# A change to a kernel

A Trainium2 kernel in raw Bass. Each change is traced through the code before it is run; then its result is given, and at the end why.

## The inputs

From the reference program:

~~~python
kernel_name = 'mk_cond_resid_d1_seqx_r2_bb4d94'
~~~

The reference program's inputs, by name, type and shape:

~~~text
x: float32 [64, 128, 512]
fside_16xSxS_0: float32 [16, 128, 128]
cond_64: float32 [64, 64]
mask_BxS_bk0: bool [64, 128]
L0_cond_g_in: float32 [512]
L0_cond_null_attn_bias: float32 [16]
L0_cond_Wq: float32 [512, 1024]
L0_cond_Wkv: float32 [512, 128]
L0_cond_Wo: float32 [1024, 512]
L0_cond_g_out: float32 [512]
~~~

## The kernel

This version passes the check below. Parts that the changes do not touch are left out, as marked.

~~~python
from contextlib import ExitStack
import concourse.bass as bass
from concourse import mybir
F32 = mybir.dt.float32
F32R = mybir.dt.float32r
U8 = mybir.dt.uint8
ALU = mybir.AluOpType
ACT = mybir.ActivationFunctionType
P = 128
B, N, DIM = 64, 128, 512
H, DH = 16, 64
INNER = H * DH
EPS = 1e-5
SCALE = DH ** -0.5
MASKED = 1e38
KT = DIM // P
WP = 4
KX = 2
XT = KT // KX
BY_PE = 2
OT = INNER // P
GB = 2
TOK = GB * N
GROUPS = B // GB
HC = 4
HALF = N // 2
BLK = 32
BOT, TOP = 2 * N, 2 * HALF
WIDE = N + HALF
CB = H // HC
CG = GB * CB
PAIRS = GROUPS // 2
CP = 2 * CG
QT = INNER // P
WBLOCKS = (BOT + TOP) // BLK
PLAN = {"pv": 6, "heads": 6, "out": 7, "stats": 8, "norm": 8, "add": 10}
LAG_T = 2
FRONT = {
    0: [("q", 6, 0), ("q", 7, 0)],
    1: [("kv", 0, 1)],
    2: [("q", 0, 1)],
    4: [("q", 1, 1), ("q", 2, 1)],
    5: [("q", 3, 1), ("q", 4, 1)],
    6: [("q", 5, 1)],
}
PARTS = [("kv", 0)] + [("q", i) for i in range(QT)]
USE = {part: j for j, part in enumerate(PARTS)}
USES = len(PARTS)
WARM = 30
STEP_HEADS, STEP_KV, STEP_STATS, STEP_TURN, STEP_XH, STEP_V, STEP_XN, STEP_XL, STEP_MASK = 2, 2, 3, 3, 3, 3, 5, 7, 7
PLACED = (1, 0, 2, 3)
ITEMS = (
    [(1, 0), (1, 1), (1, 2), (0, 0), (0, 1)],
    [(1, 0), (1, 1), (1, 2), (1, 3), (0, 1)],
)
def attention_block(nc, x, attn_bias, null_kv, mask, g_in, null_bias, wq, wkv, wo, g_out, out):
    x_pairs = x.rearrange("(q r) p d -> q p r d", r=2 * GB)
    out_pairs = out.rearrange("(q r) p d -> q p r d", r=2 * GB)
    mask_pairs = mask.rearrange("(q r) n -> q (r n)", r=2 * GB)
    with ExitStack() as ctx:
        def sb(name, shape, dt=F32):
            return ctx.enter_context(nc.sbuf_tensor(name, shape, dt))
        def psum(name, shape):
            return ctx.enter_context(nc.psum_tensor(name, shape, F32))
        def sem(name):
            return ctx.enter_context(nc.semaphore(name))
        small = sb("small", [P, 64])
        columns = iter(range(64))
        def cols(width, rows=P):
            first = [next(columns) for _ in range(width)][0]
            return small[0:rows, first:first + width]
        ident = sb("ident", [P, P])
        placing = sb("placing", [P, P])
        wq_hi, wq_lo = sb("wq_hi", [P, KT, INNER], F32R), sb("wq_lo", [P, KT, INNER], F32R)
        wkv_hi, wkv_lo = sb("wkv_hi", [P, KT, 2 * DH], F32R), sb("wkv_lo", [P, KT, 2 * DH], F32R)
        wo_hi, wo_lo = sb("wo_hi", [P, OT, DIM], F32R), sb("wo_lo", [P, OT, DIM], F32R)
        w_raw = sb("w_raw", [P, WP, KT * INNER // WP])
        bias_c = sb("bias_c", [P, CB, BOT + TOP])
        nb_row = sb("nb_row", [P, CB, 2])
        gin_col = cols(KT)
        gout_row = sb("gout_row", [P, DIM])
        nk_col = cols(1, rows=DH)
        k_shift = cols(1, rows=DH)
        nv_col = cols(1)
        v_shift = cols(1)
        minus_one = cols(2)
        causal = sb("causal", [P, HALF])
        causal_early = sb("causal_early", [P, HALF])
        eps_col = cols(2)
        pow_col = cols(2)
        x_in = sb("x_in", [P, 2, GB, DIM])
        mask_u8 = sb("mask_u8", [P, 2, GB, N], U8)
        mask_add = sb("mask_add", [P, 2, GB, N])
        x_stats = sb("x_stats", [P, GB, 6])
        x_mv = sb("x_mv", [P, GB, 2])
        x_var = cols(GB)
        x_rstd = cols(GB)
        x_mr = cols(GB)
        x_shift = cols(GB)
        xn = sb("xn", [P, GB, DIM])
        x_split = sb("x_split", [P, GB, N // BLK, P])
        x_turned = sb("x_turned", [P, KT, TOK])
        xt_hi, xt_lo = sb("xt_hi", [P, 2, KT, TOK], F32R), sb("xt_lo", [P, 2, KT, TOK], F32R)
        keys = sb("keys", [P, 2, GB, N])
        v_raw = sb("v_raw", [P, TOK])
        v_rep = sb("v_rep", [P, 2, TOK])
        v32 = sb("v32", [P, 2, GB, N // BLK, DH])
        q_sb = sb("q_sb", [P, 2, CB, 2, TOK])
        bias_b = sb("bias_b", [P, 2, BOT + TOP])
        logit_bot, logit_top = sb("logit_bot", [P, 2, 2, N + 1]), sb("logit_top", [P, 2, 2, HALF + 1])
        neg_max = sb("neg_max", [P, 2, HC])
        exp_bot, exp_top = sb("exp_bot", [P, 2, 2, N + 1]), sb("exp_top", [P, 2, 2, HALF + 1])
        w_sum = sb("w_sum", [P, 2, HC])
        w_inv = sb("w_inv", [P, 2, HC])
        w_nrm = sb("w_nrm", [P, 2, BOT + TOP])
        wt = sb("wt", [P, 2, WBLOCKS, CB, BLK])
        o_hi, o_lo = sb("o_hi", [P, 2, CB, N], F32R), sb("o_lo", [P, 2, CB, N], F32R)
        y_stats = sb("y_stats", [P, 2, 6])
        y_mv = sb("y_mv", [P, 2, 2])
        y_var = cols(2)
        y_rstd = cols(2)
        y_shift = cols(2)
        y_nrm = sb("y_nrm", [P, 2, DIM])
        y_out = sb("y_out", [P, 2, DIM])
        x_res = sb("x_res", [P, 2, DIM])
        ps_s = [psum(f"ps_s{e}", [P, 512]) for e in range(2)]
        ps_pv = [psum(f"ps_pv{g}", [P, DIM]) for g in range(4)]
        ps_proj = [psum(f"ps_proj{i}", [P, 512]) for i in range(2)]
        ps_o = ps_pv[0]
        LAST = PAIRS - 1
        N_LAST, B_LAST, F_LAST = CP * LAST + CG, B - GB, GROUPS - 1
        o_of, ps_o_of = {}, {B - 3: ps_proj[0], B - 2: ps_proj[1], B - 1: ps_s[0]}
        ld_cols, ld_rows = sem("ld_cols"), sem("ld_rows")
        ld_wkv = sem("ld_wkv")
        ld_gout = sem("ld_gout")
        ld_wq, ld_wo = [sem(f"ld_wq{i}") for i in range(WP)], [sem(f"ld_wo{i}") for i in range(WP)]
        ld_bias = sem("ld_bias")
        ld_x = [sem(f"ld_x{i}") for i in range(2)]
        ld_split = sem("ld_split")
        ld_v = sem("ld_v")
        ld_res = [sem(f"ld_res{i}") for i in range(2)]
        ld_mask = [sem(f"ld_mask{i}") for i in range(2)]
        stored = [sem(f"stored{i}") for i in range(2)]
        ident_zero, ident_made = sem("ident_zero"), sem("ident_made")
        causal_zero, causal_made = sem("causal_zero"), sem("causal_made")
        early_zero = sem("early_zero")
        placing_made, early_filled = sem("placing_made"), sem("early_filled")
        filled = sem("filled")
        waits_taken = sem("waits_taken")
        wkv_hi_made, wkv_lo_made = sem("wkv_hi_made"), sem("wkv_lo_made")
        wq_hi_made, wq_lo_made, wo_hi_made = sem("wq_hi_made"), sem("wq_lo_made"), sem("wo_hi_made")
        wo_lo_by_dve, wo_lo_by_pool = sem("wo_lo_by_dve"), sem("wo_lo_by_pool")
        shifts_made = sem("shifts_made")
        bias_shifted, bias_made = sem("bias_shifted"), sem("bias_made")
        mask_made = sem("mask_made")
        x_stat_made, x_mv_made, x_var_made = sem("x_stat_made"), sem("x_mv_made"), sem("x_var_made")
        x_rstd_made, x_mr_made, x_shift_made = sem("x_rstd_made"), sem("x_mr_made"), sem("x_shift_made")
        xn_made = sem("xn_made")
        x_turned_made = sem("x_turned_made")
        proj_done = sem("proj_done")
        xt_hi_made, xt_lo_made = sem("xt_hi_made"), sem("xt_lo_made")
        k_made, v_raw_made, v_made = sem("k_made"), sem("v_raw_made"), sem("v_made")
        q_made = sem("q_made")
        s_done, s_read = sem("s_done"), sem("s_read")
        bias_b_made = sem("bias_b_made")
        exp_made, inv_made, nrm_made = sem("exp_made"), sem("inv_made"), sem("nrm_made")
        wt_made = sem("wt_made")
        pv_done, o_hi_made, o_lo_made = sem("pv_done"), sem("o_hi_made"), sem("o_lo_made")
        o_done = sem("o_done")
        y_stat_made, y_mv_made, y_var_made, y_rstd_made, y_shift_made = (
            sem("y_stat_made"), sem("y_mv_made"), sem("y_var_made"), sem("y_rstd_made"), sem("y_shift_made"))
        y_nrm_made, y_g_made, y_out_made = sem("y_nrm_made"), sem("y_g_made"), sem("y_out_made")
        last_g_made, last_out_made = sem("last_g_made"), sem("last_out_made")
        COL_LOADS, ROW_LOADS, BIAS_LOADS, V_LOADS = 4, 2, 12, 8
        bias_raw = q_sb[:, 1].rearrange("p c u n -> p (c u n)")[:, 0:CB * (BOT + TOP)].rearrange(
            "p (c n) -> p c n", c=CB)
        PIECES = 3
        SPLITS = (N // BLK) * (P // BLK)
        wkv_raw = y_nrm[:, 0]
        def wq_piece(w, i):
            return w[:, :, INNER // WP * i:INNER // WP * (i + 1)]
        def wo_piece(w, i):
            return w[:, OT // WP * i:OT // WP * (i + 1)]
        def raw_piece(i, k):
            return w_raw[:, i].rearrange("p (k n) -> p k n", k=k)
        def wait(eng, s, value):
            if isinstance(value, int) and value <= 0:
                return
            eng.wait_ge(s, value)
        def apart(eng):
            eng.sem_inc(waits_taken, 1)
        def run_pairs(eng, body):
            body(0, True, False)
            with eng.Fori(1, PAIRS - 1) as p:
                body(p, False, False)
            body(PAIRS - 1, False, True)
        def run_pairs_ahead(eng, body):
            body(0, True, True, False)
            with eng.Fori(1, PAIRS - 2) as p:
                body(p, False, True, False)
            body(PAIRS - 2, False, False, False)
            body(PAIRS - 1, False, False, True)
        def three_ahead(p, t, loads, last):
            if t // CG and loads:
                yield 2 * p + 4, p + 2, 0
            elif not (t // CG or last):
                yield 2 * p + 3, p + 1, 1
        def bot_top(row):
            return row[:, 0:BOT].rearrange("p (e n) -> p e n", e=2), row[:, BOT:].rearrange("p (e n) -> p e n", e=2)
        def steps(first, last):
            return range(CG if first else 0, CG if last else CP)
        def live(t, lag, first, last):
            return not (first and t < lag) and t - lag < CP
        def due(what, p, t, first, last):
            for back in range(-3, 4):
                if 4 * back + PLAN[what] == t and not (first and back < 0):
                    yield 2 * GB * p + back, back
        def of_tile(ps):
            return ps[:, 0:2 * N].rearrange("p (c l q) -> p c l q", c=CB, l=2)
        def outs_before_heads(batch):
            return batch - 1 if isinstance(batch, int) and batch >= B_LAST else batch
        def place_of(o, g):
            return o[:, g // 2].rearrange("p c (l h q) -> p c l h q", l=2, h=2)[:, :, :, g % 2]
        def early_swapped(keys_):
            return keys_.rearrange("p e (a j) -> p e a j", j=BLK)[:, :, 1::-1]
        def placed(rows):
            return ((rows[0:BLK], slice(BLK, HALF)), (rows[BLK:HALF], slice(0, BLK)), (rows[HALF:N], slice(HALF, N)))
        def as_heads(xt):
            return xt[:, 0].rearrange("p k (c n) -> p (k c) n", c=2).rearrange("p (u c) n -> p u c n", u=2)
        o_of[B - 2] = as_heads(xt_hi), as_heads(xt_lo)
        def heads_of(batch):
            return o_of.get(batch, (o_hi, o_lo)) if isinstance(batch, int) else (o_hi, o_lo)
        def out_bank(batch):
            return ps_o_of.get(batch, ps_o) if isinstance(batch, int) else ps_o
        def bank_of(slot, kind, i):
            return ps_proj[(slot + (i if kind == "x" else USE[kind, i])) % 2]
        def proj_count(f, kind, i):
            before = USES * f + XT * (min(f, BY_PE - 1) + 1 if isinstance(f, int) else BY_PE)
            return before - XT + i + 1 if kind == "x" else before + USE[kind, i] + 1
        def halves_of(f, slot, i, from_pe):
            k = slice(KX * i, KX * (i + 1))
            if from_pe:
                turned = bank_of(slot, "x", i)[:]
            else:
                turned = x_turned[:, k].rearrange("p k n -> p (k n)")
            return turned, *(xt[:, slot, k].rearrange("p k n -> p (k n)") for xt in (xt_hi, xt_lo))
        def front_parts(p, t, first, last):
            if t >= CP:
                return
            for kind, i, ahead in FRONT.get(t % CG, ()):
                if last and t // CG + ahead == 2:
                    continue
                yield 2 * p + t // CG + ahead, (t // CG + ahead) % 2, kind, i
        block = ctx.enter_context(nc.Block())
        @block.sync
        def _(sp):
            def load_x(q, k):
                sp.dma_start(x_in[:, k], x_pairs[q, :, GB * k:GB * (k + 1), :]).then_inc(ld_x[k], 16)
            def load_mask(q, k):
                sp.dma_start(mask_u8[:, k].rearrange("p b n -> p (b n)"),
                             mask_pairs[q, TOK * k:TOK * (k + 1)].partition_broadcast(P)).then_inc(ld_mask[k], 16)
            def load_x_and_mask(q, k):
                sp.wait_ge(xn_made, GB * (2 * q + k - 1))
                apart(sp)
                sp.wait_ge(mask_made, 2 * q + k - 1)
                apart(sp)
                load_x(q, k)
                load_mask(q, k)
            def load_res(q, i):
                for rows, at in placed(x_pairs[q, :, i, :]):
                    sp.dma_start(x_res[at, i % GB], rows).then_inc(ld_res[i % GB], 16)
            def split_x(f):
                wait(sp, xn_made, GB * (f + 1))
                apart(sp)
                wait(sp, x_turned_made, f - BY_PE)
                apart(sp)
                for a in range(N // BLK):
                    for r in range(P // BLK):
                        sp.dma_start(x_split[BLK * r:BLK * (r + 1), :, PLACED[a]],
                                     xn[BLK * a:BLK * (a + 1), :, P * r:P * (r + 1)]).then_inc(ld_split, 16)
            def spread_v(f):
                wait(sp, v_raw_made, f + 1)
                apart(sp)
                wait(sp, v_made, f)
                apart(sp)
                for a in range(2):
                    for i in range(P // BLK):
                        sp.dma_start(v_rep[BLK * i:BLK * (i + 1), a],
                                     v_raw[DH + BLK * a:DH + BLK * (a + 1)]).then_inc(ld_v, 16)
            def store(p, back, reload):
                b = back % GB
                if isinstance(p, int) and p == LAST and back == 3:
                    sp.wait_ge(last_out_made, 1)
                else:
                    sp.wait_ge(y_out_made, 2 * GB * p + back + 1)
                apart(sp)
                for rows, at in placed(out_pairs[p + back // (2 * GB), :, back % (2 * GB), :]):
                    sp.dma_start(rows, y_out[at, b]).then_inc(stored[b], 16)
                if reload:
                    load_res(p + (back + 2) // (2 * GB), (back + 2) % (2 * GB))
            for b in range(GB):
                sp.sem_inc(stored[b], 16 * PIECES)
            load_x(0, 0)
            sp.dma_start(wkv_raw.rearrange("p (k n) -> p k n", k=KT),
                         wkv.rearrange("(k p) n -> p k n", p=P)).then_inc(ld_wkv, 16)
            for i in range(WP):
                sp.dma_start(raw_piece(i, KT), wq_piece(wq.rearrange("(k p) n -> p k n", p=P), i)).then_inc(ld_wq[i], 16)
            by_head = attn_bias.rearrange("(c u e) i j -> u e i c j", u=2, e=2)
            for u in range(2):
                up = slice(HALF * u, HALF * (u + 1))
                for e in range(2):
                    sp.dma_start(bias_raw[up, :, N * e:N * (e + 1)], by_head[u, e, HALF:N]).then_inc(ld_bias, 16)
                    for a in range(2):
                        row = HALF * u + BLK * PLACED[a]
                        sp.dma_start(bias_raw[row:row + BLK, :, BOT + HALF * e:BOT + HALF * (e + 1)],
                                     by_head[u, e, BLK * a:BLK * (a + 1), :, 0:HALF]).then_inc(ld_bias, 16)
            load_x(0, 1)
            load_mask(0, 1)
            def load_wo(i):
                sp.wait_ge(wq_lo_made, KT * (i + 1))
                sp.dma_start(raw_piece(i, OT // WP),
                             wo_piece(wo.rearrange("(k p) n -> p k n", p=P), i)).then_inc(ld_wo[i], 16)
            load_wo(0)
            load_x_and_mask(1, 0)
            load_wo(1)
            spread_v(0)
            load_wo(2)
            load_wo(3)
            for i in range(GB):
                load_res(0, i)
            sp.dma_start(gout_row[:], g_out.partition_broadcast(P)).then_inc(ld_gout, 16)
            def body(p, first, loads, last):
                if not last:
                    load_x_and_mask(p + 1, 1)
                if first:
                    split_x(BY_PE)
                else:
                    store(p, -2, True)
                spread_v(2 * p + 1)
                if not last:
                    split_x(2 * p + 3)
                if not first:
                    store(p, -1, True)
                if loads:
                    load_x_and_mask(p + 2, 0)
                store(p, 0, True)
                if not last:
                    spread_v(2 * p + 2)
                if loads:
                    split_x(2 * p + 4)
                store(p, 1, True)
                if last:
                    store(p, 2, False)
                    store(p, 3, False)
            body(0, True, True, False)
            with sp.Fori(1, PAIRS - 2) as p:
                body(p, False, True, False)
            body(PAIRS - 2, False, False, False)
            body(PAIRS - 1, False, False, True)
            for b in range(GB):
                sp.wait_ge(stored[b], 16 * PIECES * (GROUPS + 1))
        @block.tensor
        def _(pe):
            def scores(p, t):
                m, slot, b = CP // 2 * p + t // 2, t // CG, t // CB % GB
                wait(pe, s_read, 4 * m)
                if t // CB % GB == 0:
                    wait(pe, q_made, QT * (2 * p + t // CG) + HC // 2 * (t % CB) + 4)
                    if t % CB == 0:
                        wait(pe, k_made, 2 * (2 * p + t // CG) + 2)
                apart(pe)
                for s, late in ((0, 1), (1, 1), (0, 0), (1, 0)):
                    from_ = N * b + HALF * late
                    for e in range(2):
                        rows = slice(DH * e, DH * (e + 1))
                        scored = ps_s[e][:, WIDE * s:WIDE * s + N] if late else ps_s[e][:, WIDE * s + N:WIDE * (s + 1)]
                        for u in range(2):
                            mm = pe.matmul(scored[HALF * u:HALF * (u + 1)],
                                           q_sb[rows, slot, t % CB + s, u, from_:from_ + HALF],
                                           keys[rows, slot, b, 0:N if late else HALF],
                                           start=(s == 0 and late == 1), stop=(s == 1 and late == 0))
                            if s == 1 and not late:
                                mm.then_inc(s_done, 1)
            def values(p, batch, back):
                slot, b = back // GB % 2, back % GB
                wait(pe, wt_made, CB * batch + CB)
                wait(pe, o_lo_made, 4 * batch)
                if not (isinstance(batch, int) and batch >= B_LAST):
                    wait(pe, y_nrm_made, batch)
                if back % GB == 0:
                    wait(pe, v_made, 2 * p + back // GB + 1)
                apart(pe)
                for r in range(len(ITEMS[1])):
                    for g in range(4):
                        if r >= len(ITEMS[g % 2]):
                            continue
                        late, j = ITEMS[g % 2][r]
                        rows = slice(BLK * g, BLK * (g + 1))
                        for e in range(2):
                            block = N // BLK * e + j if late else 2 * (N // BLK) + HALF // BLK * e + j
                            mm = pe.matmul(of_tile(ps_pv[g])[DH * e:DH * (e + 1), :, late], v32[rows, slot, b, j],
                                           wt[rows, b, block],
                                           start=(r == 0), stop=(r == len(ITEMS[g % 2]) - 1))
                            if r == len(ITEMS[g % 2]) - 1:
                                mm.then_inc(pv_done, 1)
            def project_out_half(batch, u):
                hi, lo = heads_of(batch)
                todo = [(o, w, c) for c in range(CB) for o, w in ((hi, wo_hi), (hi, wo_lo), (lo, wo_hi))]
                wait(pe, o_lo_made, 4 * batch + 2 + 2 * u)
                for j, (o, w, c) in enumerate(todo):
                    mm = pe.matmul(out_bank(batch)[:], o[:, u, c], w[:, 2 * c + u], start=(u == 0 and j == 0),
                                   stop=(u == 1 and j == len(todo) - 1))
                if u == 1:
                    mm.then_inc(o_done, 1)
            def project_out(batch):
                for u in range(2):
                    project_out_half(batch, u)
            def project(ps, slot, w_hi, w_lo, cols):
                todo = [(k, w, xt) for k in range(KT) for w, xt in ((w_hi, xt_hi), (w_lo, xt_hi), (w_hi, xt_lo))]
                for j, (k, w, xt) in enumerate(todo):
                    mm = pe.matmul(ps[:, 0:TOK], w[:, k, cols], xt[:, slot, k], start=(j == 0), stop=(j == len(todo) - 1))
                return mm
            def front(f, slot, kind, i):
                ps = bank_of(slot, kind, i)
                by_pe = isinstance(f, int) and f < BY_PE
                if kind == "x":
                    wait(pe, q_made, QT * f - XT + i + 1)
                    if i == 0:
                        wait(pe, xn_made, GB * (f + 1))
                    for j in range(KX * GB):
                        k, b = KX * i + j // GB, j % GB
                        mm = pe.matmul(ps[:, N * j:N * (j + 1)], xn[:, b, P * k:P * (k + 1)], placing[:],
                                       start=(j == 0), stop=(j == KX * GB - 1))
                elif kind == "kv":
                    if isinstance(f, int) and f == 0:
                        pe.wait_ge(wkv_lo_made, KT)
                    if not by_pe:
                        wait(pe, q_made, QT * f - 1)
                    wait(pe, xt_lo_made, XT * (f + 1))
                    mm = project(ps, slot, wkv_hi, wkv_lo, slice(0, 2 * DH))
                else:
                    if i == 0 and not by_pe:
                        wait(pe, q_made, QT * f)
                    elif i == 1:
                        wait(pe, v_raw_made, f + 1)
                    elif i > 1:
                        wait(pe, q_made, QT * f + i - 1)
                    if isinstance(f, int) and f == 0:
                        wait(pe, wq_lo_made, KT * (i * WP // QT + 1))
                    mm = project(ps, slot, wq_hi, wq_lo, slice(P * i, P * (i + 1)))
                mm.then_inc(proj_done, 1)
            def first_group():
                pe.wait_ge(ident_made, 1)
                pe.wait_ge(placing_made, 2)
                for _ in range(WARM):
                    pe.transpose(ps_s[0][:, 0:P], ident[:], ident[:])
                for i in range(XT):
                    front(0, 0, "x", i)
                front(0, 0, "kv", 0)
                for i in range(4):
                    front(0, 0, "q", i)
                scores(0, 0)
                for i in range(4, QT):
                    front(0, 0, "q", i)
                scores(0, 2)
                for i in range(XT):
                    front(1, 1, "x", i)
                front(1, 1, "kv", 0)
                front(1, 1, "q", 0)
                scores(0, 4)
                front(1, 1, "q", 1)
                front(1, 1, "q", 2)
                scores(0, 6)
                front(1, 1, "q", 3)
                front(1, 1, "q", 4)
                values(0, 0, 0)
                front(1, 1, "q", 5)
                pe.wait_ge(wo_lo_by_dve, WP // 2)
                pe.wait_ge(wo_lo_by_pool, WP // 2)
                project_out(0)
            def body(p, first, last):
                if first:
                    first_group()
                for t in steps(first, last):
                    if t % 2 == 0 and t < CP:
                        scores(p, t)
                    for batch, back in due("pv", p, t, first, last):
                        values(p, batch, back)
                    for f, slot, kind, i in front_parts(p, t, first, last):
                        front(f, slot, kind, i)
                    for batch, back in due("out", p, t, first, last):
                        project_out(batch)
                if last:
                    last_group(p)
            def last_group(p):
                scores(p, CG)
                front(F_LAST, 1, "q", 6)
                front(F_LAST, 1, "q", 7)
                scores(p, CG + 2)
                values(p, B_LAST - 1, 1)
                scores(p, CG + 4)
                pe.wait_ge(q_made, QT * GROUPS)
                project_out_half(B_LAST - 1, 0)
                scores(p, CG + 6)
                project_out_half(B_LAST - 1, 1)
                values(p, B_LAST, 2)
                project_out_half(B_LAST, 0)
                values(p, B_LAST + 1, 3)
                project_out_half(B_LAST, 1)
                pe.wait_ge(s_read, 2 * CP * PAIRS)
                project_out(B_LAST + 1)
            run_pairs(pe, body)
        @block.vector
        def _(dve):
            def logits(n, t):
                s = t % 2
                wait(dve, bias_b_made, n + 1)
                wait(dve, s_done, 2 * (n - s) + 4)
                wait(dve, exp_made, n - 1)
                apart(dve)
                for i, (bias, out_) in enumerate(zip(bot_top(bias_b[:, s]), (logit_bot[:, s], logit_top[:, s]))):
                    keys_ = bias.shape[2]
                    for e in range(2):
                        from_ = WIDE * s + N * i
                        ins = nc.vector.tensor_tensor_reduce(
                            out_[:, e, 0:keys_], ps_s[e][:, from_:from_ + keys_], bias[:, e], -1.0, 0.0,
                            ALU.add, ALU.min, neg_max[:, s, 2 * i + e:2 * i + e + 1])
                    ins.then_inc(s_read, 1)
            def inverse(n, t):
                s = t % 2
                wait(dve, exp_made, n + 1)
                wait(dve, nrm_made, n - 1)
                nc.vector.reciprocal(w_inv[:, s], w_sum[:, s]).then_inc(inv_made, 1)
            def transposed(n, batch, t):
                s, c, par = t % 2, t % CB, t // CB % 2
                wait(dve, nrm_made, n + 1)
                if c == 0:
                    wait(dve, pv_done, 8 * (batch - 1))
                nc.vector.transpose(wt[:, par, :, c], w_nrm[:, s]).then_inc(wt_made, 1)
            def heads_lo(batch, g):
                hi, lo = heads_of(batch)
                wait(dve, o_hi_made, 4 * batch + g + 1)
                wait(dve, o_done, outs_before_heads(batch))
                nc.vector.scalar_tensor_tensor(out=place_of(lo, g), in0=of_tile(ps_pv[g]), scalar=nv_col[:, 0:1],
                                               in1=place_of(hi, g).bitcast(F32), op0=ALU.add,
                                               op1=ALU.subtract).then_inc(o_lo_made, 1)
            def out_stats(batch, back):
                b = back % GB
                wait(dve, o_done, batch + 1)
                wait(dve, y_mv_made, batch)
                nc.vector.bn_stats(y_stats[:, b], out_bank(batch)[:]).then_inc(y_stat_made, 1)
            def out_mean_var(batch, back):
                b = back % GB
                wait(dve, y_stat_made, batch + 1)
                apart(dve)
                nc.vector.bn_aggr(y_mv[:, b], y_stats[:, b]).then_inc(y_mv_made, 1)
            def x_stats_of(q, k):
                f = 2 * q + k
                wait(dve, ld_x[k], 16 * q + 16)
                for b in range(GB):
                    wait(dve, x_mv_made, GB * f + b - 1)
                    nc.vector.bn_stats(x_stats[:, b], x_in[:, k, b]).then_inc(x_stat_made, 1)
            def x_mean_var_of(f):
                wait(dve, x_shift_made, f)
                for b in range(GB):
                    wait(dve, x_stat_made, GB * f + b + 1)
                    apart(dve)
                    nc.vector.bn_aggr(x_mv[:, b], x_stats[:, b]).then_inc(x_mv_made, 1)
            def turned(f):
                wait(dve, ld_split, 16 * SPLITS * (f - BY_PE + 1))
                wait(dve, xt_lo_made, XT * f)
                nc.vector.transpose(x_turned[:].rearrange("p k (a j) -> p a k j", j=BLK),
                                    x_split[:].rearrange("p b a (k i) -> p (b a) k i", i=BLK)).then_inc(x_turned_made, 1)
            def x_low(f, slot, i, from_pe):
                x_raw, hi, lo = halves_of(f, slot, i, from_pe)
                wait(dve, xt_hi_made, XT * f + i + 1)
                nc.vector.tensor_tensor(lo, x_raw, hi.bitcast(F32), ALU.subtract).then_inc(xt_lo_made, 1)
            def mask_of(f, k):
                wait(dve, ld_mask[k], 8 * (f - k) + 16)
                wait(dve, bias_b_made, CG * (f - 1))
                nc.vector.tensor_scalar(mask_add[:, k, :, 0:HALF].rearrange("p b (a j) -> p b a j", j=BLK),
                                        early_swapped(mask_u8[:, k, :, 0:HALF]), MASKED, -MASKED, ALU.mult, ALU.add)
                nc.vector.tensor_scalar(mask_add[:, k, :, HALF:N], mask_u8[:, k, :, HALF:N], MASKED, -MASKED,
                                        ALU.mult, ALU.add).then_inc(mask_made, 1)
            def spread_v_of(f, slot):
                wait(dve, ld_v, 16 * V_LOADS * (f + 1))
                wait(dve, pv_done, 8 * (2 * f - 2))
                nc.vector.transpose(v32[:, slot].rearrange("p b j (a d) -> p a (b j) d", a=2),
                                    v_rep[:].rearrange("p a (j k) -> p a j k", k=BLK)).then_inc(v_made, 1)
            def front(f, slot, kind, i):
                if kind == "x":
                    x_low(f, slot, i, True)
                elif kind == "q":
                    wait(dve, proj_done, proj_count(f, kind, i))
                    nc.vector.tensor_copy(q_sb[:, slot, i // 2, i % 2], bank_of(slot, kind, i)[:, 0:TOK]).then_inc(q_made, 1)
            nc.vector.memset(eps_col[:], EPS)
            nc.vector.memset(pow_col[:], -0.5)
            nc.vector.memset(minus_one[:], -1.0)
            nc.vector.memset(logit_bot[:, :, :, N:N + 1], 0.0)
            nc.vector.memset(logit_top[:, :, :, HALF:HALF + 1], 0.0).then_inc(filled, 1)
            dve.wait_ge(ident_made, 1)
            nc.vector.tensor_copy(placing[:].rearrange("p (a j) -> p a j", j=BLK)[:, 0:2],
                                  ident[:].rearrange("p (a j) -> p a j", j=BLK)[:, 1::-1]).then_inc(placing_made, 1)
            nc.vector.tensor_copy(placing[:, HALF:N], ident[:, HALF:N]).then_inc(placing_made, 1)
            x_stats_of(0, 0)
            x_mean_var_of(0)
            dve.wait_ge(ld_cols, 16 * COL_LOADS)
            dve.wait_ge(wkv_hi_made, KT)
            for k in range(KT):
                nc.vector.scalar_tensor_tensor(
                    out=wkv_lo[:, k], in0=wkv_raw[:, 2 * DH * k:2 * DH * (k + 1)], scalar=gin_col[:, k:k + 1],
                    in1=wkv_hi[:, k].bitcast(F32), op0=ALU.mult, op1=ALU.subtract).then_inc(wkv_lo_made, 1)
            nc.vector.tensor_scalar(k_shift[:], nk_col[:], -SCALE, None, ALU.mult).then_inc(shifts_made, 1)
            nc.vector.tensor_scalar(v_shift[:], nv_col[:], -1.0, None, ALU.mult).then_inc(shifts_made, 1)
            mask_of(0, 0)
            def wq_low(i):
                dve.wait_ge(wq_hi_made, KT * (i + 1))
                for k in range(KT):
                    nc.vector.scalar_tensor_tensor(
                        out=wq_piece(wq_lo, i)[:, k], in0=raw_piece(i, KT)[:, k], scalar=gin_col[:, k:k + 1],
                        in1=wq_piece(wq_hi, i)[:, k].bitcast(F32), op0=ALU.mult,
                        op1=ALU.subtract).then_inc(wq_lo_made, 1)
            def wo_low(i):
                dve.wait_ge(wo_hi_made, i + 1)
                nc.vector.tensor_tensor(wo_piece(wo_lo, i), raw_piece(i, OT // WP), wo_piece(wo_hi, i).bitcast(F32),
                                        ALU.subtract).then_inc(wo_lo_by_dve, 1)
            def first_group():
                def q_copies(f, *tiles):
                    for i in tiles:
                        front(f, f, "q", i)
                def turn(t):
                    for s in range(2):
                        transposed(t + s, t // CB, t + s)
                def x_low_of(f, from_pe):
                    for i in range(XT):
                        x_low(f, f % 2, i, from_pe)
                x_low_of(0, True)
                wq_low(0)
                q_copies(0, 0)
                wq_low(1)
                q_copies(0, 1)
                wq_low(2)
                q_copies(0, 2, 3)
                wq_low(3)
                logits(0, 0)
                x_stats_of(0, 1)
                x_mean_var_of(1)
                logits(1, 1)
                inverse(0, 0)
                x_stats_of(1, 0)
                x_mean_var_of(2)
                inverse(1, 1)
                logits(2, 2)
                x_low_of(1, True)
                logits(3, 3)
                turn(0)
                inverse(2, 2)
                mask_of(1, 1)
                wo_low(2)
                inverse(3, 3)
                dve.wait_ge(bias_made, 3 * CB)
                q_copies(1, 0)
                logits(4, 4)
                logits(5, 5)
                turn(2)
                q_copies(1, 1)
                inverse(4, 4)
                wo_low(3)
                inverse(5, 5)
                q_copies(1, 2)
                spread_v_of(0, 0)
                logits(6, 6)
                logits(7, 7)
                turn(4)
                q_copies(1, 3)
                inverse(6, 6)
                q_copies(1, 4)
                inverse(7, 7)
                turned(BY_PE)
                for g in range(4):
                    heads_lo(0, g)
                q_copies(1, 5)
                mask_of(2, 0)
                x_low_of(BY_PE, False)
                x_stats_of(1, 1)
                x_mean_var_of(3)
            def body(p, first, loads, last):
                if first:
                    first_group()
                for t in steps(first, last):
                    n = CP * p + t
                    parts = list(front_parts(p, t, first, last))
                    if t % 2 == 0:
# ... lines 694 to 713 left out
                        for lag in (LAG_T, LAG_T - 1):
                            if live(t, LAG_T, first, last):
                                transposed(n - lag, 2 * GB * p + (t - LAG_T) // CB, (t - lag) % CP)
                        if t < CP:
                            inverse(n, t)
# ... lines 719 to 740 left out
            def last_group():
                def turn(t):
                    for s in range(2):
                        transposed(N_LAST + t + s, B_LAST + (t + s) // CB, CG + t + s)
                def heads(batch):
                    for g in range(4):
                        heads_lo(batch, g)
# ... lines 748 to 784 left out
            def last_out():
                b = (B - 1) % GB
                dve.wait_ge(y_mv_made, B)
                dve.wait_ge(y_out_made, B_LAST)
                nc.vector.scalar_tensor_tensor(out=y_nrm[:, b], in0=out_bank(B - 1)[:], scalar=y_mv[:, b, 0:1],
                                               in1=gout_row[:], op0=ALU.subtract, op1=ALU.mult).then_inc(last_g_made, 1)
                dve.wait_ge(last_g_made, 1)
                dve.wait_ge(y_rstd_made, B)
                dve.wait_ge(ld_res[b], 16 * PIECES * GROUPS)
                dve.wait_ge(stored[b], 16 * PIECES * GROUPS)
                nc.vector.scalar_tensor_tensor(out=y_out[:, b], in0=y_nrm[:, b], scalar=y_rstd[:, b:b + 1],
                                               in1=x_res[:, b], op0=ALU.mult, op1=ALU.add).then_inc(last_out_made, 1)
            run_pairs_ahead(dve, body)
        @block.scalar
        def _(act):
# ... lines 800 to 812 left out
            def heads_hi(batch, g):
                hi, _ = heads_of(batch)
                wait(act, pv_done, 8 * batch + 8)
                wait(act, o_done, outs_before_heads(batch))
                nc.scalar.activation(place_of(hi, g), of_tile(ps_pv[g]), ACT.Identity,
                                     bias=nv_col[:, 0:1]).then_inc(o_hi_made, 1)
            def out_norm(batch, back):
                b = back % GB
                wait(act, y_shift_made, batch + 1)
                nc.scalar.activation(y_nrm[:, b], out_bank(batch)[:], ACT.Identity, bias=y_shift[:, b:b + 1],
                                     scale=y_rstd[:, b:b + 1]).then_inc(y_nrm_made, 1)
# ... lines 824 to 836 left out
            def x_high(f, slot, i, from_pe):
                x_raw, hi, lo = halves_of(f, slot, i, from_pe)
                if from_pe:
                    wait(act, proj_done, proj_count(f, "x", i))
                else:
                    wait(act, x_turned_made, f - BY_PE + 1)
                    wait(act, proj_done, proj_count(f - 2, "q", QT - 1))
                nc.scalar.copy(hi, x_raw).then_inc(xt_hi_made, 1)
            def front(f, slot, kind, i):
                if kind == "x":
                    x_high(f, slot, i, True)
                elif kind == "kv":
                    ps = bank_of(slot, kind, i)
                    wait(act, proj_done, proj_count(f, kind, i))
                    for half in range(2):
                        nc.scalar.activation(keys[DH * half:DH * (half + 1), slot].rearrange("p b n -> p (b n)"),
                                             ps[0:DH, 0:TOK], ACT.Identity,
                                             bias=k_shift[:, 0:1], scale=SCALE).then_inc(k_made, 1)
                    wait(act, ld_v, 16 * V_LOADS * f)
                    nc.scalar.activation(v_raw[DH:P], ps[DH:P, 0:TOK], ACT.Identity,
                                         bias=v_shift[DH:P, 0:1]).then_inc(v_raw_made, 1)
            act.dma_start(gin_col[:], g_in.rearrange("(k p) -> p k", p=P),
                          allow_slow_non_contiguous=True).then_inc(ld_cols, 16)
            act.dma_start(nk_col[:], null_kv[0].rearrange("(d o) -> d o", o=1)).then_inc(ld_cols, 16)
            for half in range(2):
# ... lines 862 to 866 left out
            for u in range(2):
                act.dma_start(nb_row[HALF * u:HALF * (u + 1)], null_by_head[u].partition_broadcast(HALF),
                              allow_slow_non_contiguous=True).then_inc(ld_rows, 16)
            act.wait_ge(ld_cols, 16 * COL_LOADS)
            act.wait_ge(ld_wkv, 16)
# ... lines 872 to 876 left out
            def wq_high(i):
                act.wait_ge(ld_wq[i], 16)
                for k in range(KT):
                    nc.scalar.activation(wq_piece(wq_hi, i)[:, k], raw_piece(i, KT)[:, k], ACT.Copy,
                                         scale=gin_col[:, k:k + 1]).then_inc(wq_hi_made, 1)
            def wo_high(i):
                act.wait_ge(ld_wo[i], 16)
                nc.scalar.copy(wo_piece(wo_hi, i), raw_piece(i, OT // WP)).then_inc(wo_hi_made, 1)
            def first_group():
                def q_copies(*tiles):
                    for i in tiles:
                        wait(act, proj_done, proj_count(0, "q", i))
                        nc.scalar.copy(q_sb[:, 0, i // 2, i % 2], bank_of(0, "q", i)[:, 0:TOK]).then_inc(q_made, 1)
                def soft(t):
                    exponentials(t, t, 1)
                    exponentials(t, t, 0)
                def x_high_of(f, from_pe):
                    for i in range(XT):
                        x_high(f, f % 2, i, from_pe)
                x_high_of(0, True)
                wq_high(0)
                act.wait_ge(shifts_made, 2)
                front(0, 0, "kv", 0)
                for i in range(1, WP):
                    wq_high(i)
                wo_high(0)
                q_copies(4)
                soft(0)
                q_copies(5, 6)
                x_norm(1, 1)
                q_copies(7)
                soft(1)
                wo_high(1)
                x_high_of(1, True)
                x_norm(BY_PE, 0)
                soft(2)
                front(1, 1, "kv", 0)
                soft(3)
                wo_high(2)
                soft(4)
                wo_high(3)
                soft(5)
                soft(6)
                soft(7)
                for g in range(4):
                    heads_hi(0, g)
                x_high_of(BY_PE, False)
                x_norm(3, 1)
# ... lines 925 to 951 left out
                def soft(t):
                    exponentials(N_LAST + t, CG + t, 1)
                    exponentials(N_LAST + t, CG + t, 0)
                def heads(batch):
                    for g in range(4):
                        heads_hi(batch, g)
# ... lines 958 to 970 left out
        def _(pool):
            def masked_bias(n, g, t):
                slot, b, c, s = t // CG % 2, t // CB % GB, t % CB, t % 2
                if t % CG == 0:
                    wait(pool, mask_made, g + 1)
                wait(pool, s_read, 2 * (n - 1))
                for out_, bias in zip(bot_top(bias_b[:, s]), bot_top(bias_c[:, c])):
                    keys_ = out_.shape[2]
                    key_mask = mask_add[:, slot, b, 0:keys_].unsqueeze(1).to_broadcast([P, 2, keys_])
                    ins = nc.gpsimd.tensor_tensor(out_, bias, key_mask, ALU.add)
                ins.then_inc(bias_b_made, 1)
            def normalize(n, t):
                s = t % 2
                wait(pool, inv_made, n + 1)
                wait(pool, wt_made, n - 1)
                for i, (out_, w_exp) in enumerate(zip(bot_top(w_nrm[:, s]), (exp_bot, exp_top))):
                    keys_ = out_.shape[2]
                    ins = nc.gpsimd.tensor_tensor(out_, w_exp[:, s, :, 0:keys_],
                                                  w_inv[:, s, 2 * i:2 * i + 2].unsqueeze(2).to_broadcast([P, 2, keys_]),
                                                  ALU.mult)
                ins.then_inc(nrm_made, 1)
            def x_rstd_of(f):
                wait(pool, x_mv_made, GB * (f + 1))
                wait(pool, x_rstd_made, f)
                nc.gpsimd.tensor_tensor(x_var[:], x_mv[:, :, 1], eps_col[:], ALU.add).then_inc(x_var_made, 1)
                wait(pool, x_var_made, f + 1)
                wait(pool, xn_made, GB * f)
                nc.gpsimd.tensor_tensor(x_rstd[:], x_var[:], pow_col[:], ALU.pow).then_inc(x_rstd_made, 1)
                wait(pool, x_rstd_made, f + 1)
                wait(pool, x_shift_made, f)
                nc.gpsimd.tensor_tensor(x_mr[:], x_mv[:, :, 0], x_rstd[:], ALU.mult).then_inc(x_mr_made, 1)
                wait(pool, x_mr_made, f + 1)
                nc.gpsimd.tensor_tensor(x_shift[:], x_mr[:], minus_one[:], ALU.mult).then_inc(x_shift_made, 1)
            def y_rstd_of(batch, back):
                b = back % GB
                c = slice(b, b + 1)
                wait(pool, y_mv_made, batch + 1)
                nc.gpsimd.tensor_tensor(y_var[:, c], y_mv[:, b, 1:2], eps_col[:, 0:1], ALU.add).then_inc(y_var_made, 1)
                wait(pool, y_var_made, batch + 1)
                if isinstance(batch, int) and batch >= B_LAST:
                    wait(pool, y_nrm_made, batch - 1)
                nc.gpsimd.tensor_tensor(y_rstd[:, c], y_var[:, c], pow_col[:, 0:1], ALU.pow).then_inc(y_rstd_made, 1)
            def y_scale(batch, back):
                b = back % GB
                c = slice(b, b + 1)
                y_rstd_of(batch, back)
                wait(pool, y_rstd_made, batch + 1)
                apart(pool)
                nc.gpsimd.tensor_scalar(y_shift[:, c], y_mv[:, b, 0:1], -1.0, y_rstd[:, c], ALU.mult,
                                        ALU.mult).then_inc(y_shift_made, 1)
            def residual(batch, back):
                b = back % GB
                wait(pool, y_nrm_made, batch + 1)
                nc.gpsimd.tensor_tensor(y_nrm[:, b], y_nrm[:, b], gout_row[:], ALU.mult).then_inc(y_g_made, 1)
                wait(pool, y_g_made, batch + 1)
                wait(pool, ld_res[b], stored_before(batch, b) + 16 * PIECES)
                wait(pool, stored[b], stored_before(batch, b) + 16 * PIECES)
                nc.gpsimd.tensor_tensor(y_out[:, b], y_nrm[:, b], x_res[:, b], ALU.add).then_inc(y_out_made, 1)
            def stored_before(batch, b):
                return 8 * PIECES * (batch - b)
            nc.gpsimd.memset(ident[:], 0.0).then_inc(ident_zero, 1)
            pool.wait_ge(ident_zero, 1)
            nc.gpsimd.affine_select(out=ident[:], in_=ident[:], compare_op=ALU.not_equal, fill=1.0, base=0,
                                    pattern=[[-1, P]], channel_multiplier=1).then_inc(ident_made, 1)
            nc.gpsimd.memset(causal[:], 0.0).then_inc(causal_zero, 1)
# ... lines 1036 to 1055 left out
            def make_bias(c):
                null = nb_row[:, c].unsqueeze(2).to_broadcast([P, 2, HALF])
                null_blocks = nb_row[:, c].unsqueeze(2).unsqueeze(3).to_broadcast([P, 2, 2, BLK])
                raw_late, raw_early = bot_top(bias_raw[:, c])
                late, early = bot_top(bias_c[:, c])
# ... lines 1061 to 1068 left out
                for own, mask_ in ((late[:, :, HALF:N], causal), (early, causal_early)):
                    nc.gpsimd.tensor_tensor(own, own, mask_[:].unsqueeze(1).to_broadcast([P, 2, HALF]),
                                            ALU.add).then_inc(bias_made, 1)
                pool.wait_ge(bias_made, 3 * c + 3)
            def wo_low(i):
                pool.wait_ge(wo_hi_made, i + 1)
                nc.gpsimd.tensor_tensor(wo_piece(wo_lo, i), raw_piece(i, OT // WP), wo_piece(wo_hi, i).bitcast(F32),
                                        ALU.subtract).then_inc(wo_lo_by_pool, 1)
            def first_group():
                def bias(n):
                    masked_bias(n, n // CG, n)
                pool.wait_ge(ld_rows, 16 * ROW_LOADS)
                pool.wait_ge(ld_bias, 16 * BIAS_LOADS)
                make_bias(0)
                make_bias(1)
                bias(0)
                bias(1)
                make_bias(2)
                make_bias(3)
                x_rstd_of(1)
                bias(2)
                normalize(0, 0)
                x_rstd_of(BY_PE)
                bias(3)
                normalize(1, 1)
                bias(4)
                wo_low(0)
                normalize(2, 2)
                bias(5)
                normalize(3, 3)
                bias(6)
                normalize(4, 4)
                bias(7)
                wo_low(1)
                normalize(5, 5)
                bias(8)
                normalize(6, 6)
                bias(9)
                normalize(7, 7)
                x_rstd_of(3)
# ... lines 1109 to 1130 left out
                def bias(t):
                    masked_bias(N_LAST + t, F_LAST, CG + t)
                def normal(t):
                    normalize(N_LAST + t, CG + t)
# ... lines 1135 to 1154 left out
_INS = ["x", "fside_16xSxS_0", "cond_64", "mask_BxS_bk0", "L0_cond_g_in", "L0_cond_null_attn_bias", "L0_cond_Wq",
        "L0_cond_Wkv", "L0_cond_Wo", "L0_cond_g_out"]
def kernel(**inputs):
# ... lines 1158 to 1163 left out
    for name in _INS:
        a = _np.ascontiguousarray(inputs[name])
        arrays[f"in_{name}_dram"] = a
        args.append(nc.dram_tensor(f"in_{name}_dram", a.shape, _mybir.dt.from_np(a.dtype), kind="ExternalInput").ap())
    out = nc.dram_tensor("out_dram", (B, N, DIM), F32, kind="ExternalOutput").ap()
# ... lines 1169 to 1172 left out
~~~

## The check

Each version is built for the chip and then run in the instruction-level simulator with its race detector on. The run must end, and the outputs must be finite and agree with the reference within bounds. A version can fail by a data race, a semaphore race, a deadlock, NaN or inf, wrong values, a read of memory that it has not written, or a refusal by the build. The simulator fills memory that was never written with NaN and refuses most reads of bytes that still belong to an earlier tile. The race detector takes semaphore waits and drains, with what follows from them, as order. Queue order serves between TensorE's matmuls and transposes, except in the row-tile case below; on another engine it does not order a compute instruction's write after an earlier compute instruction's read, whatever the distance. It also counts as data races, when nothing orders them, two engines on one PSUM bank and 32-partition quadrant, reads included; two matmuls from different row tiles of one tiling mode into one bank and quadrant; and two Pool instructions in which different Q7 cores both read or both write the same 16 partitions, the cores being counted from each operand's start partition. A wait on an engine's compute instruction covers its earlier compute instructions. Most reads of SBUF or PSUM bytes last written under another tensor's name are refused, padding included.

## Change 1, to the kernel above

~~~diff
--- before.py
+++ after.py
@@ -46,7 +46,7 @@
 PARTS = [("kv", 0)] + [("q", i) for i in range(QT)]
 USE = {part: j for j, part in enumerate(PARTS)}
 USES = len(PARTS)
-WARM = 30
+WARM = 6
 STEP_HEADS, STEP_KV, STEP_STATS, STEP_TURN, STEP_XH, STEP_V, STEP_XN, STEP_XL, STEP_MASK = 2, 2, 3, 3, 3, 3, 5, 7, 7
 PLACED = (1, 0, 2, 3)
 ITEMS = (
@@ -73,6 +73,7 @@
         placing = sb("placing", [P, P])
         wq_hi, wq_lo = sb("wq_hi", [P, KT, INNER], F32R), sb("wq_lo", [P, KT, INNER], F32R)
         wkv_hi, wkv_lo = sb("wkv_hi", [P, KT, 2 * DH], F32R), sb("wkv_lo", [P, KT, 2 * DH], F32R)
+        home = sb("home", [P, 8])
         wo_hi, wo_lo = sb("wo_hi", [P, OT, DIM], F32R), sb("wo_lo", [P, OT, DIM], F32R)
         w_raw = sb("w_raw", [P, WP, KT * INNER // WP])
         bias_c = sb("bias_c", [P, CB, BOT + TOP])
@@ -405,9 +406,11 @@
                                 mm.then_inc(pv_done, 1)
             def project_out_half(batch, u):
                 hi, lo = heads_of(batch)
-                todo = [(o, w, c) for c in range(CB) for o, w in ((hi, wo_hi), (hi, wo_lo), (lo, wo_hi))]
-                wait(pe, o_lo_made, 4 * batch + 2 + 2 * u)
+                todo = [(hi, w, c) for c in range(CB) for w in (wo_hi, wo_lo)] + [(lo, wo_hi, c) for c in range(CB)]
+                wait(pe, o_hi_made, 4 * batch + 2 + 2 * u)
                 for j, (o, w, c) in enumerate(todo):
+                    if j == 2 * CB:
+                        wait(pe, o_lo_made, 4 * batch + 2 + 2 * u)
                     mm = pe.matmul(out_bank(batch)[:], o[:, u, c], w[:, 2 * c + u], start=(u == 0 and j == 0),
                                    stop=(u == 1 and j == len(todo) - 1))
                 if u == 1:
@@ -452,8 +455,9 @@
             def first_group():
                 pe.wait_ge(ident_made, 1)
                 pe.wait_ge(placing_made, 2)
+                four = ident[:].unsqueeze(1).to_broadcast([P, 4, P])
                 for _ in range(WARM):
-                    pe.transpose(ps_s[0][:, 0:P], ident[:], ident[:])
+                    pe.matmul(ps_s[0][:].rearrange("p (i n) -> p i n", i=4), ident[:], four, start=True, stop=True)
                 for i in range(XT):
                     front(0, 0, "x", i)
                 front(0, 0, "kv", 0)
~~~

### Trace

1. Hunks in order.
- `WARM` 30 to 6: trip count of the warm-up loop on TensorE, writing `ps_s[0]`.
- New SBUF tensor `home`, [128, 8] fp32, 32 bytes per partition, placed between `wkv_lo` and `wo_hi`; later tensors shift.
- `project_out_half`: `todo` is reordered to eight `hi` matmuls, then four `lo`; the opening wait moves from `o_lo_made` to `o_hi_made`; the `o_lo_made` wait sits before `j == 8`. Touches `out_bank(batch)`, `ps_pv`, `o_hi`, `o_lo`.
- Warm-up: a transpose into `ps_s[0][:, 0:P]` becomes an fp32 matmul with `four`, [128, 4, 128] with step 0, filling all 512 columns of `ps_s[0]`.

2. `home`. No printed line reads or writes it. Growth is 32 bytes; the space sum is skipped. The shift is a multiple of 4, so fp32 operands keep element alignment.

3. Warm-up matmul. Who writes `ident`? `affine_select(...).then_inc(ident_made, 1)`, and `pe.wait_ge(ident_made, 1)` precedes the loop. The output is 4 × 128 = 512 fp32 columns, one bank, which the Trainium skill, "PSUM — Partial Sum Buffer", gives as the limit of one matmul. On a step-0 moving operand the Trainium skill does not say; dim 0 remains the partition dim. Do leftover ones reach the scores? The first `scores` matmul per half has `start=(s == 0 and late == 1)`, clearing the bank's bits on its quadrants; later ones overwrite at fresh columns 192..319, 128..191, 320..383. `logits` reads columns 0..383, all rewritten.

4. Products. `CB` = 4; per half the set is (hi, wo_hi), (hi, wo_lo), (lo, wo_hi) for c = 0..3, twelve as before. `start` stays on `u == 0 and j == 0`, `stop` on j = 11 of u = 1. Only the summation order differs.

5. Reads of `hi` and `lo`. `place_of(o, g)` writes `o[:, g // 2]`, so half u needs g = 2u, 2u+1. Batch 0, u = 0: `o_hi_made` ≥ 2 covers g = 0, 1, and `o_lo_made` ≥ 2 stands before the first `lo` read. u = 1: both ≥ 4. Batch 30: 122 and 124. These SBUF reads are ordered.

6. What else did the old wait guard? `ps_o = ps_pv[0]`, so the output bank is also the bank `heads_lo` reads for g = 0: `in0=of_tile(ps_pv[g])`. `out_bank` returns `ps_o` for batches 0 to 60, since `ps_o_of` holds only 61, 62, 63. The old `o_lo_made` ≥ 4·batch + 2 put the first matmul after VectorE's reads of `ps_pv[0]` and `ps_pv[1]`. Does another wait order them now?

7. Batch 0 by hand. TensorE: `values(0, 0, 0)` waits `wt_made` ≥ 4, `o_lo_made` ≥ 0 (skipped), `v_made` ≥ 1. `front(1, 1, "q", 5)` waits `q_made` ≥ 8 + 5 − 1 = 12. Group 0 gives 8 increments, then `q_copies(1, 0)` to `(1, 3)` give 9 to 12; `q_copies(1, 3)` stands before `for g in range(4): heads_lo(0, g)` on VectorE. `wo_lo_by_dve` ≥ 2 is met by `wo_low(3)`, earlier still. `wo_lo_by_pool` ≥ 2 comes from Pool's `wo_low(1)`; the waits before it (`s_read`, `inv_made`, `wt_made`, `mask_made`, `wo_hi_made`) all point to work ahead of `heads_lo(0, 0)`.

8. The new wait, `o_hi_made` ≥ 2. It is met by ScalarE's `heads_hi(0, 0)` and `heads_hi(0, 1)`, which wait `pv_done` ≥ 8 and `o_done` ≥ 0. `heads_lo(0, 0)` itself waits `o_hi_made` ≥ 1, so it follows `heads_hi(0, 0)`, and nothing in `heads_hi(0, 1)` waits for it. `exponentials` and `x_norm` are partly left out; the finding does not rest on them, as `heads_lo(0, 0)` cannot precede the `heads_hi` loop.

9. Consequence. Matmul j = 0 of `project_out_half(0, 0)` writes `ps_pv[0][:]`, 128 partitions by 512 columns, with `start=True`. `heads_lo(0, 0)` reads columns 0..255 of that bank. No semaphore chain links them: the `o_lo_made` ≥ 2 wait arrives only at j = 8, eight writes late. The Trainium skill, "PSUM — Partial Sum Buffer", states that two engines on one bank and quadrant collide. The same gap recurs at batch 30 (wait 122 on `o_hi_made`) and batch 60. Batches 61 to 63 write `ps_proj[0]`, `ps_proj[1]`, `ps_s[0]`, which `heads_lo` does not read.

10. Deadlock or semaphore race? `heads_hi` needs `pv_done` and `o_done` of earlier TensorE work only, so the new wait is reachable. In the printed lines `o_hi_made` has one incrementing engine, ScalarE, whose queue is strict FIFO by the same PSUM page. Each value names one instruction.

11. Weighing. A build refusal of the broadcast operand would come first, but no printed line or known rule shows one. The unordered TensorE write against VectorE's read of `ps_pv[0]` holds on every schedule, from batch 0. Wrong `o_lo` values would only follow from it. The forecast is a data race on `ps_pv[0]` at the first `project_out(0)` matmul.

Verdict before the run: it fails with a data race (chance of passing: 4 in 100).

### Result

The version failed with a data race.

~~~text
PsumBankConflict: PSUM bank conflict (core 0): PE WRITE(ps_pv0) and the earlier DVE READ(ps_pv0) both use PSUM bank 2, partitions 0-31, and nothing orders them: the earlier instruction is DVE instruction #141 and engine PE is only synchronized with DVE instructions through #136.
Prior Instruction I-3003 : DVE TensorScalarPtr wait:S[o_hi_made]>=1 out=[dt.float32r@o_lo_set:[[1024, 128], [64, 8], [1, 32]]] in=[dt.float32@ps_pv0_set:[[512, 128], [1, 256]], dt.float32@small_set+6:[[64, 128], [1, 1]], dt.float32@o_hi_set:[[1024, 128], [64, 8], [1, 32]]] op0=AluOpType.add reverse0=False op1=AluOpType.subtract reverse1=False apply_transpose=False is_tensor_scalar_addr=False is_scalar_tensor_tensor=True is_tensor_tensor_scan=False negate_second_output=False  update:S[o_lo_made]++1
Current Instruction I-965 :  PE Matmult wait:S[o_hi_made]>=2 out=[dt.float32@ps_pv0_set:[[512, 128], [1, 512]]] in=[dt.float32r@wo_hi_set:[[4096, 128], [1, 512]], dt.float32r@o_hi_set:[[1024, 128], [1, 128]]] start_tensor_calc=True stop_tensor_calc=False tile_size=(128, 128) tile_position=(0, 0) 
~~~

## Trying a fix

Step 9 found it: PE `I-965`, waiting `o_hi_made` ≥ 2, writes `ps_pv0`, bank 2, which DVE #141 (`I-3003`, `heads_lo(0, 0)`) reads; PE knows DVE only through #136. For `ps_o`, half 0 must first wait `o_lo_made` ≥ 4·batch + 1; waiting for g = 1 is unnecessary there.

~~~diff
--- before.py
+++ after.py
@@ -409,4 +409,6 @@
                 todo = [(hi, w, c) for c in range(CB) for w in (wo_hi, wo_lo)] + [(lo, wo_hi, c) for c in range(CB)]
                 wait(pe, o_hi_made, 4 * batch + 2 + 2 * u)
+                if u == 0 and out_bank(batch) is ps_o:
+                    wait(pe, o_lo_made, 4 * batch + 1)
                 for j, (o, w, c) in enumerate(todo):
                     if j == 2 * CB:
~~~

`o_lo_made` ≥ 4·batch + 1 covers the only VectorE head read of `ps_pv[0]`; `o_hi_made` covers ScalarE's. Half 1 follows in TensorE's queue. `heads_lo(batch, 0)` needs only earlier outputs and `heads_hi`, so no cycle appears. Batches 61 to 63 use other banks, ordered by `q_made` or `s_read`. The remaining risk is a hidden second fault in the warm-up or an order formerly supplied by the stronger wait, but none is visible. Chance of passing: 91 in 100.

The patched version passed the check.

The patch cures the fault: it adds only the order that half 0 needs before it writes `ps_o`, and gives up the overlap of its first `hi` matmuls with `heads_lo(batch, 0)` for batches 0 to 60. The rest of the change stays, and no other place needs mending. The warm-up matmul, `home` and the reordered `todo` passed together, none tested alone; the patched version was not run on a chip.

## Why change 1 failed

The rule is in the message and in the Trainium skill, "PSUM — Partial Sum Buffer": accesses of two engines to one bank and quadrant must be ordered, here by a semaphore wait. Before the change, `wait(pe, o_lo_made, 4 * batch + 2 + 2 * u)` ahead of the first matmul supplied that order.

A chip would be exposed too: by that page an overlap raises `PSUM_COLLISION` with wrong reads, and a read after the write would form `o_lo` from overwritten data (not run).

The trace in hindsight. Steps 6, 8 and 9 decided it, and for batch 0 their finding holds, as do the counts 12, 122, 124 and the columns 0..255. Step 9's claim that the gap recurs at batches 30 and 60 rests on left-out lines of the VectorE body, and the message shows batch 0 only. Step 7's list of Pool waits omits, among others, `x_mv_made` and `xn_made` in `x_rstd_of`; `xn_made` likely comes from the left-out `x_norm`. Step 8 passed over the left-out `exponentials` and `x_norm`. The message closes both gaps, since it gives the last VectorE instruction that TensorE is ordered with. The doubt in steps 3 and 11 over the step-0 operand `four` is settled for the build and the simulator, since the patched version keeps it; on a chip it is not run.

To carry over. When a wait ahead of a matmul group is moved later or switched to another engine's semaphore, check what it guarded besides the operands: resolve aliases of the output bank, such as `ps_o = ps_pv[0]`, and confirm that every other engine's read or write of that bank, in the quadrants the group writes, is ordered against the group's writes.
